# A change to a kernel

A Trainium2 kernel in Tile for eight cores. Each change is traced through the code before it is run; then its result is given, and at the end why.

## The inputs

From the reference program:

~~~python
kernel_name = 'mk_adaln_d1_jaxref_r8_904135'
~~~

The reference program's inputs, by name, type and shape, before any split over the cores:

~~~text
L0_attn_x: bfloat16 [4, 1024, 128]
L0_attn_W1: bfloat16 [128, 256]
L0_attn_b1: bfloat16 [256]
L0_attn_W2: bfloat16 [128, 256]
L0_attn_b2: bfloat16 [256]
L0_attn_conv_w: bfloat16 [256, 4]
L0_attn_conv_b: bfloat16 [256]
L0_attn_A_log: bfloat16 [256, 16]
L0_attn_x_proj_w: bfloat16 [256, 96]
L0_attn_dt_proj_w: bfloat16 [64, 256]
L0_attn_dt_proj_b: bfloat16 [256]
L0_attn_D_skip: bfloat16 [256]
L0_attn_Wo: bfloat16 [256, 128]
L0_attn_bo: bfloat16 [128]
L0_ffn_router_w: bfloat16 [8, 128]
L0_ffn_gate_w: bfloat16 [8, 352, 128]
L0_ffn_up_w: bfloat16 [8, 352, 128]
L0_ffn_down_w: bfloat16 [8, 128, 352]
L0_c: bfloat16 [4, 128]
L0_wmod: bfloat16 [128, 768]
~~~

## The kernel

This version passes the check below.

~~~python
import ml_dtypes
import numpy as np
from concourse import bass, mybir
from concourse.libnrt import PhysicalAddress, get_dma_mask_from_physical, logical_to_physical_core_id
BF = mybir.dt.bfloat16
F32 = mybir.dt.float32
F16 = mybir.dt.float16
OP = mybir.AluOpType
AF = mybir.ActivationFunctionType
GROUP = [list(range(8))]
DIRECT = 1
def input_shard_spec():
    batch = ("core_a", "core_b")
    every = ("core_a", "core_b", "hbm")
    return {
        "L0_attn_x": (batch, None, None),
        "L0_c": (batch, None),
        "L0_attn_W2": (None, "hbm"),
        "L0_attn_b2": ("hbm",),
        "L0_attn_A_log": ("hbm", None),
        "L0_attn_dt_proj_b": ("hbm",),
        "L0_attn_D_skip": ("hbm",),
        "L0_attn_dt_proj_w": (None, "hbm"),
        "L0_ffn_gate_w": (every, None, None),
        "L0_ffn_up_w": (every, None, None),
        "L0_ffn_down_w": (every, None, None),
    }
def some_engines(mask, n, skip=0):
    e = [i for i in range(16) if mask >> i & 1]
    return sum(1 << i for i in e[skip:skip + n])
def kernel(tc, ins, outs):
    nc = tc.nc
    V, S, G, P = nc.vector, nc.scalar, nc.gpsimd, nc.tensor
    inp = {k.replace("L0_attn_", "").replace("L0_ffn_", "").replace("L0_", ""): v for k, v in ins.items()}
    out = outs[0]
    bf = ml_dtypes.bfloat16
    eye = np.eye(128, dtype=np.float32)
    zst = np.zeros((128, 56), np.float32)
    zst[np.arange(128), 24 + np.arange(128) // 16] = 1
    k_eye = nc.inline_tensor(eye.astype(bf), "k_eye")
    k_small = nc.inline_tensor(np.concatenate([np.full((128, 128), 0.125), zst], 1).astype(bf), "k_small")
    with (
        tc.sbuf_pool(name="one", bufs=1) as one,
        tc.sbuf_pool(name="rot", bufs=4) as rot,
        tc.sbuf_pool(name="two", bufs=2) as two,
        tc.sbuf_pool(name="deep", bufs=6) as deep,
        tc.psum_pool(name="pm", bufs=3) as pm,
        tc.psum_pool(name="pb", bufs=1) as pb,
        tc.psum_pool(name="py", bufs=1) as py,
    ):
        def sb(shape, name, dt=BF):
            return one.tile(shape, dt, name=name)
        def ps2():
            return pm.tile([128, 2, 512], F32, name="mm")
        def ps():
            return ps2()[:, 0]
        warm = sb([128, 512], "warm")
        V.memset(warm[:], 0.0)
        pwarm = py.tile([128, 512], F32, name="y")
        def keep_warm(n):
            for _ in range(n):
                P.matmul(pwarm[:], lhsT=warm[:, 0:128], rhs=warm[:], start=True, stop=True)
        recv = [sb([128, 2, 256], f"recv{c}") for c in range(2)]
        gat = [sb([128, 2, 4, 2, 128], f"gat{c}") for c in range(2)]
        wmine = sb([128, 1088], "wmine")
        wall = sb([128, 8, 1088], "wall")
        for c in range(2):
            V.memset(gat[c][:].rearrange("p a b h f -> p (a b h f)").bitcast(F32), 0.0)
        V.memset(wmine[:, 960:1088], 0.0)
        with tc.collective(replica_groups=GROUP, shared_outs=[recv[0][:], recv[1][:], gat[0][:], gat[1][:], wall[:]], sems=5) as cc, \
                tc.manual_schedule(engines={mybir.EngineType.Activation, mybir.EngineType.PE, mybir.EngineType.DVE}):
            sems = cc.sems
            S.preload_act_table_set("natural_log_exp_and_others")
            xt = sb([128, 8, 128], "xt")
            x = inp["x"][0]
            for c in range(2):
                nc.sync.dma_start(xt[:, 4 * c:4 * c + 4], x[512 * c:512 * c + 512].rearrange("(p j) f -> p j f", j=4))
                if c == 0:
                    wmod = sb([128, 768], "wmod")
                    nc.sync.dma_start(wmod[:, 0:256], inp["wmod"][:, 0:256])
            ccol = sb([128, 1], "ccol")
            S.dma_start(ccol[:], inp["c"].rearrange("o d -> d o"))
            ident = sb([128, 128], "ident")
            S.dma_start(ident[:], k_eye[:])
            cwr = sb([1, 1024], "cwr")
            S.dma_start(cwr[:], inp["conv_w"].rearrange("d k -> (d k)").unsqueeze(0))
            W1 = sb([128, 2, 128], "W1")
            G.dma_start(W1[:], inp["W1"].rearrange("p (h d) -> p h d", h=2))
            alog = sb([128, 16], "alog")
            G.dma_start(alog[:], inp["A_log"][:, :])
            colb = sb([128, 8], "colb")
            cwd = sb([128, 2, 4], "cwd")
            nc.sync.dma_start(cwd[:], inp["conv_w"].rearrange("(h p) k -> p h k", h=2))
            nc.sync.dma_start(colb[:, 0:2], inp["b1"].rearrange("(h p) -> p h", h=2))
            nc.sync.dma_start(colb[:, 2:4], inp["conv_b"].rearrange("(h p) -> p h", h=2))
            wx = sb([128, 2, 96], "wx")
            nc.sync.dma_start(wx[:], inp["x_proj_w"].rearrange("(h p) c -> p h c", h=2))
            dtw = sb([64, 128], "dtw")
            nc.sync.dma_start(dtw[:], inp["dt_proj_w"][:, :])
            nc.sync.dma_start(colb[:, 5:6], inp["dt_proj_b"][:].unsqueeze(1))
            ksm = sb([128, 184], "ksm")
            nc.sync.dma_start(ksm[:], k_small[:])
            one8, zsel = ksm[:, 0:128], ksm[:, 128:184]
            W2 = sb([128, 128], "W2")
            nc.sync.dma_start(W2[:], inp["W2"][:, :])
            nc.sync.dma_start(colb[:, 4:5], inp["b2"][:].unsqueeze(1))
            nc.sync.dma_start(colb[:, 6:7], inp["D_skip"][:].unsqueeze(1))
            nc.sync.dma_start(wmod[:, 256:768], inp["wmod"][:, 256:768])
            gw = sb([88, 4, 128], "gw")
            uw = sb([88, 4, 128], "uw")
            dw = sb([128, 352], "dw")
            nc.sync.dma_start(gw[:], inp["gate_w"][0].rearrange("(t p) h -> p t h", p=88))
            nc.sync.dma_start(uw[:], inp["up_w"][0].rearrange("(t p) h -> p t h", p=88))
            nc.sync.dma_start(dw[:], inp["down_w"][0])
            rw = sb([8, 128], "rw")
            nc.sync.dma_start(rw[:], inp["router_w"][:, :])
            Wo = sb([128, 2, 128], "Wo")
            nc.sync.dma_start(Wo[:], inp["Wo"].rearrange("(h p) f -> p h f", p=128))
            bob = sb([128, 128], "bob")
            nc.sync.dma_start(bob[:], inp["bo"][:].unsqueeze(0).broadcast_to([128, 128]))
            own = (nc.sync.partition_id() & 1) * 128
            xres = sb([128, 4, 128], "xres")
            nc.sync.dma_start(xres[:], x.rearrange("(a p two) f -> p a (two f)", two=2, p=128)[:, :, bass.ds(own, 128)])
            half_v = nc.vector.partition_id() & 1
            half_p = nc.tensor.partition_id() & 1
            cst = sb([128, 4], "cst", F32)
            V.memset(cst[:, 0:1], 1e-5)
            V.memset(cst[:, 1:2], 1e-19)
            V.memset(cst[:, 2:3], 1.0)
            mhalf = sb([128, 4], "mhalf", F32)
            V.memset(mhalf[:], -0.5)
            eps5, eps19, onec = cst[:, 0:1], cst[:, 1:2], cst[:, 2:3]
            onesr = sb([1, 128], "onesr")
            V.memset(onesr[:], 1.0)
            hTe = sb([128, 514], "hTe")
            hTo = sb([128, 514], "hTo")
            for t in (hTe, hTo):
                V.memset(t[:, 0:2], 0.0)
            hb = sb([128, 8, 2, 514], "hb")
            G.memset(hb[:, :, :, 0:1], 0.0)
            L1 = sb([128, 2048], "L1")
            LA = sb([128, 2048], "LA")
            A = sb([128, 16], "A")
            Ae = sb([128, 16], "Ae", F32)
            L1v, LAv = L1[:].rearrange("p (a n) -> p a n", n=16), LA[:].rearrange("p (a n) -> p a n", n=16)
            for z in range(2):
                G.tensor_copy(L1v[:, z * 64:z * 64 + 64], ident[:, z * 64:z * 64 + 64].unsqueeze(2).broadcast_to([128, 64, 16]))
            sc = sb([128, 4], "sc", F32)
            schl = sb([128, 2], "schl")
            mods = sb([128, 8], "mods", F32)
            sa, ca1, sbm, cb1, gac, gbc = (mods[:, i:i + 1] for i in range(6))
            def silu_c():
                V.tensor_scalar(sc[:, 1:2], sc[:, 0:1], scalar1=1.0, scalar2=None, op0=OP.add)
                yield
                V.reciprocal(sc[:, 2:3], sc[:, 1:2])
                yield
                V.tensor_mul(sc[:, 3:4], sc[:, 2:3], ccol[:])
                yield
                V.tensor_copy(schl[:, 0:1], sc[:, 3:4])
                yield
                V.tensor_sub(schl[:, 1:2], sc[:, 3:4], schl[:, 0:1])
            def modcol(cols_):
                pmod = ps()
                for q, j in enumerate(cols_):
                    for z in range(2):
                        P.matmul(pmod[:, q:q + 1], lhsT=wmod[:, j * 128:(j + 1) * 128], rhs=schl[:, z:z + 1], start=(q == 0 and z == 0), stop=(z == 1), skip_group_check=True)
                return pmod
            st1 = sb([128, 8, 6], "st1", F32)
            mv1 = sb([128, 8, 2], "mv1", F32)
            rs1 = sb([128, 8], "rs1", F32)
            xh = sb([128, 8, 128], "xh")
            def stats(c, fill=()):
                fill = iter(fill)
                for j in range(c * 4, c * 4 + 4):
                    V.bn_stats(st1[:, j], xt[:, j])
                    next(fill, None)
                for j in range(c * 4, c * 4 + 4):
                    V.bn_aggr(mv1[:, j], st1[:, j])
                    next(fill, None)
                sl = slice(c * 4, c * 4 + 4)
                if c == 0:
                    S.activation(rs1[:, sl], mv1[:, sl, 1], AF.Ln, bias=eps5)
                    S.activation(rs1[:, sl], rs1[:, sl], AF.Exp, scale=-0.5)
                else:
                    G.tensor_scalar(rs1[:, sl], mv1[:, sl, 1], scalar1=1e-5, scalar2=None, op0=OP.add)
                    G.tensor_tensor(rs1[:, sl], rs1[:, sl], mhalf[:], op=OP.pow)
            def norm(c):
                for j in range(c * 4, c * 4 + 4):
                    V.tensor_scalar(xh[:, j], xt[:, j], scalar1=mv1[:, j, 0:1], scalar2=rs1[:, j:j + 1], op0=OP.subtract, op1=OP.mult)
            def streams(c):
                pt = ps()
                ptb = pt.bitcast(BF)
                for j in range(4):
                    P.transpose(ptb[:, j * 128:(j + 1) * 128], xh[:, c * 4 + j], ident[:])
                pv = ptb[:, 0:512].rearrange("d (a b p) -> d b a p", a=2, b=2)
                for par, dst in enumerate((hTe, hTo)):
                    dv = dst[:, 2 + 256 * c:258 + 256 * c].rearrange("d (p a) -> d a p", a=2)
                    if par == 0 or c == 1:
                        V.tensor_scalar(dv, pv[:, par], scalar1=ca1, scalar2=sa, op0=OP.mult, op1=OP.add)
                    else:
                        S.activation(dv, pv[:, par], AF.Identity, bias=sa, scale=ca1)
            W1k = sb([128, 2, 4, 128], "W1k")
            def w1k_rows():
                pc = ps2()
                for h in range(2):
                    P.matmul(pc[:, h], lhsT=onesr[:], rhs=cwr[:, h * 512:(h + 1) * 512], start=True, stop=True)
                return pc[:, 0], pc[:, 1]
            def w1k(h, pc):
                V.tensor_mul(W1k[:, h], pc.rearrange("p (d k) -> p k d", k=4), W1[:, h].unsqueeze(1).broadcast_to([128, 4, 128]))
            cols = sb([128, 8], "cols", F32)
            bc = sb([128, 2, 4], "bc", F32)
            fix = sb([128, 2, 3], "fix", F32)
            fixb = sb([128, 2, 4], "fixb")
            ub = sb([128, 2], "ub", F32)
            def bias_cols():
                V.tensor_mul(bc[:], cwd[:], colb[:, 0:2].unsqueeze(2).broadcast_to([128, 2, 4]))
                V.tensor_scalar(fix[:, :, 1], bc[:, :, 0], scalar1=-1.0, scalar2=None, op0=OP.mult)
                V.tensor_sub(fix[:, :, 2], fix[:, :, 1], bc[:, :, 1])
                V.tensor_add(ub[:], colb[:, 2:4], bc[:, :, 3])
                V.tensor_sub(fix[:, :, 0], fix[:, :, 2], bc[:, :, 2])
                V.tensor_sub(ub[:], ub[:], fix[:, :, 0])
                V.tensor_copy(fixb[:, :, 0:3], fix[:])
            b2c, dtb, Dc = cols[:, 4:5], cols[:, 5:6], cols[:, 6:7]
            diagD = sb([128, 128], "diagD")
            def late_cols():
                G.tensor_copy(cols[:, 4:7], colb[:, 4:7])
                G.tensor_scalar(diagD[:], ident[:], scalar1=Dc, scalar2=None, op0=OP.mult)
            def la_piece(z):
                (V if z == 0 else G).tensor_mul(LAv[:, z * 32:z * 32 + 32], L1v[:, z * 32:z * 32 + 32], A[:].unsqueeze(1).broadcast_to([128, 32, 16]))
            wxt = sb([64, 2, 128], "wxt")
            weff = sb([128, 2, 128], "weff")
            wbc = sb([128, 2, 2, 8, 16], "wbc")
            def fold_a():
                pt = ps()
                ptb = pt.bitcast(BF)
                for h in range(2):
                    P.transpose(ptb[0:64, h * 128:(h + 1) * 128], wx[:, h, 0:64], ident[:])
                V.tensor_copy(wxt[:], ptb[0:64, 0:256].rearrange("p (h f) -> p h f", h=2))
            def fold_b():
                pt = ps()
                for h in range(2):
                    P.matmul(pt[:, h * 128:(h + 1) * 128], lhsT=wxt[:, h], rhs=dtw[:], start=(h == 0), stop=True, skip_group_check=True)
                V.tensor_copy(weff[:], pt[:, 0:256].rearrange("p (h f) -> p h f", h=2))
            for h in range(2):
                G.tensor_copy(wbc[:, h], wx[:, h, 64:96].rearrange("p (b n) -> p b n", b=2).unsqueeze(2).broadcast_to([128, 2, 8, 16]))
            U = [sb([128, 2, 512], f"U{c}") for c in range(2)]
            gt = [sb([128, 512], f"gt{c}") for c in range(2)]
            D = [sb([128, 512], f"D{c}") for c in range(2)]
            ds_ = [sb([128, 256], f"ds{c}") for c in range(2)]
            du_ = [sb([128, 512], f"du{c}") for c in range(2)]
            lnd = [sb([128, 256], f"lnd{c}", F16) for c in range(2)]
            dup = [sb([128, 8, 2, 256], f"dup{c}") for c in range(2)]
            BC = [sb([128, 2, 2, 256], f"BC{c}") for c in range(2)]
            ve = [sb([128, 256], f"ve{c}") for c in range(2)]
            yg = [sb([128, 2, 256], f"yg{c}") for c in range(2)]
            taps = (((hTo, 2), (hTe, 1), (hTo, 1), (hTe, 0)), ((hTe, 1), (hTo, 1), (hTe, 0), (hTo, 0)))
            def conv(c, h):
                pu = ps()
                for par in range(2):
                    for k, (src, sh) in enumerate(taps[par]):
                        o = 2 + 256 * c - sh
                        P.matmul(pu[:, par * 256:par * 256 + 256], lhsT=W1k[:, h, k], rhs=src[:, o:o + 256], start=(par == 0 and k == 0), stop=(c == 1 and k == 3), skip_group_check=True)
                if c == 0:
                    P.matmul(pu[:, 0:2], lhsT=ident[:], rhs=fixb[:, h, 0:2], start=False, stop=True, skip_group_check=True)
                    P.matmul(pu[:, 256:257], lhsT=ident[:], rhs=fixb[:, h, 2:3], start=False, stop=True, skip_group_check=True)
                S.activation(U[c][:, h], pu, AF.Sigmoid, bias=ub[:, h:h + 1])
            def gates(c):
                pu = ps()
                for par, src in enumerate((hTe, hTo)):
                    P.matmul(pu[:, par * 256:par * 256 + 256], lhsT=W2[:], rhs=src[:, 2 + 256 * c:258 + 256 * c], start=(par == 0), stop=True, skip_group_check=True)
                S.activation(gt[c][:], pu, AF.Sigmoid, bias=b2c)
            def project(lhs, c, pz):
                for h in range(2):
                    P.matmul(pz, lhsT=lhs(h), rhs=U[c][:, h], start=(h == 0), stop=(h == 1))
            def front(c):
                pz = ps()
                project(lambda h: weff[:, h], c, pz)
                pbc = ps2()
                project(lambda h: wbc[:, h, 0], c, pbc[:, 0])
                project(lambda h: wbc[:, h, 1], c, pbc[:, 1])
                if c == 0:
                    keep_warm(9)
                m = two.tile([128, 512], F32, name="sm")
                V.tensor_scalar(m[:], pz, scalar1=dtb, scalar2=40.0, op0=OP.add, op1=OP.min)
                S.activation(m[:], m[:], AF.Exp)
                S.activation(m[:], m[:], AF.Ln, bias=onec)
                (V.tensor_copy if c == 0 else S.copy)(BC[c][:].rearrange("p a b t -> p b a t"), pbc[:].rearrange("p b (a t) -> p b a t", a=2))
                yield
                V.scalar_tensor_tensor(D[c][:], in0=pz, scalar=dtb, in1=m[:], op0=OP.add, op1=OP.max)
                V.tensor_add(ds_[c][:], D[c][:, 0:256], D[c][:, 256:512])
                V.tensor_mul(du_[c][:], D[c][:], U[c][:, bass.ds(half_v, 1), :].squeeze(1))
                for q in range(DIRECT if c == 0 else 0, 8):
                    for j in range(2):
                        i = q + 8 * j
                        nc.sync.dma_start(dup[c][:, q, j], du_[c][8 * i:8 * i + 8, 256:512].unsqueeze(1).broadcast_to([8, 16, 256]))
            def skip_terms(c):
                bcp = two.tile([128, 256], BF, name="bcp")
                V.tensor_mul(bcp[:], BC[c][:, 0, 0], BC[c][:, 0, 1])
                pc = ps()
                P.matmul(pc[:, 0:256], lhsT=one8, rhs=bcp[:], start=True, stop=True)
                yield
                V.tensor_mul(ve[c][:], du_[c][:, 0:256], pc[:, 0:256])
            def unit_front(c, q):
                a2 = deep.tile([128, 2, 256], F32, name="a2")
                gae = deep.tile([128, 2, 2, 256], BF, name="gae")
                direct = c == 0 and q < DIRECT
                if q == 0:
                    S.activation(lnd[c][:], du_[c][:, 0:256], AF.Ln, bias=eps19)
                def select(pp, lo, terms):
                    for ti, (L, rhs) in enumerate(terms):
                        for j in range(2):
                            g0 = 64 * j
                            lt = slice((q + 8 * j) * 128, (q + 8 * j + 1) * 128)
                            P.matmul(pp[:, j, lo:lo + 256], lhsT=L[g0:g0 + 64, lt], rhs=rhs[g0:g0 + 64], start=(lo == 0 and ti == 0), stop=(ti == len(terms) - 1), skip_group_check=True)
                py_, px = ps2(), ps2()
                if direct:
                    select(px, 0, ((L1, du_[c][:, 256:512]),))
                    S.copy(dup[c][:, q], px[:, :, 0:256])
                    px = ps2()
                select(py_, 0, ((LA, D[c][:, 256:512]), (L1, lnd[c][:])))
                S.activation(gae[:, 0], py_[:, :, 0:256], AF.Exp)
                select(px, 0, ((LA, ds_[c][:]),))
                select(px, 256, ((LA, D[c][:, 0:256]),))
                S.activation(a2[:], px[:, :, 0:256], AF.Exp)
                S.activation(gae[:, 1], px[:, :, 256:512], AF.Exp)
                return a2, gae
            def bcast(ap):
                return ap.unsqueeze(1).broadcast_to([128, 2, 256])
            def unit_mul(c, q, a2, gae):
                bb = rot.tile([128, 2, 256], BF, name="bb")
                ge = rot.tile([128, 2, 2, 256], BF, name="ge")
                (G if q % 2 else V).tensor_mul(bb[:], dup[c][:, q], bcast(BC[c][:, 1, 0]))
                V.tensor_mul(ge[:], gae[:], BC[c][:, 0].unsqueeze(2).broadcast_to([128, 2, 2, 256]))
                return bb, ge
            def unit_b(bb, ge):
                b2 = pb.tile([128, 512], F32, name="b2")
                for z in range(2):
                    P.matmul(b2[:], lhsT=ident[:], rhs=(ge[:, 0] if z else bb[:]).rearrange("p j t -> p (j t)"), start=(z == 0), stop=(z == 1))
                return b2
            def unit_scan(c, q, a2, ge, b2):
                hc = rot.tile([128, 2, 2, 256], BF, name="hc")
                for j in range(2):
                    init = 0.0 if c == 0 else hb[:, q, j, 256:257]
                    V.tensor_tensor_scan(hb[:, q, j, 256 * c + 1:256 * c + 257], a2[:, j], b2[:, j * 256:(j + 1) * 256], init, OP.mult, OP.add)
                G.tensor_mul(hc[:, 1], hb[:, q, :, 256 * c + 1:256 * c + 257], bcast(BC[c][:, 1, 1]))
                V.tensor_mul(hc[:, 0], hb[:, q, :, 256 * c:256 * c + 256], ge[:, 1])
                return hc
            def unit_y(c, q, hc, ypsum):
                for j in range(2):
                    o = 32 * (q // 4) + 64 * j
                    z0 = 24 - 8 * (q % 4)
                    P.matmul(ypsum[o:o + 32, :], lhsT=zsel[:, z0:z0 + 32], rhs=hc[:, :, j], start=(q % 4 == 0), stop=False, skip_group_check=True)
            def finish_y(c, ypsum):
                P.matmul(ypsum[:], lhsT=diagD[:], rhs=U[c][:, bass.ds(half_p, 1), :].squeeze(1), start=False, stop=False, skip_group_check=True)
                P.matmul(ypsum[:, 0:256], lhsT=ident[:], rhs=ve[c][:], start=False, stop=True, skip_group_check=True)
                V.tensor_mul(yg[c][:].rearrange("p a t -> p (a t)"), ypsum[:], gt[c][:])
            def exchange(c):
                for arm in tc.SwitchCoreId([mybir.EngineType.Pool], n=128):
                    ph = arm.pa.phys
                    rank = arm.logical % 8
                    base = arm.logical - rank
                    tr = []
                    for j in (0, 1):
                        d = logical_to_physical_core_id(base + (rank & ~1) + j, 0, trn_type="TRN2")
                        pa = PhysicalAddress.from_phys(d)
                        m = get_dma_mask_from_physical(ph, d)
                        tr.append(bass.RemoteDMATransfer(dma_engine_mask=some_engines(m, 8, 8 * j), srcs=[yg[c][:, j]], dsts=[bass.Dst(recv[c][:, rank & 1, :], rid=pa.rid, pnc=pa.pnc, write_sem=sems[c].sem)], alu_op=bass.HOSTGEN_ALU_COPY))
                    cc.remote_dma_fused(tr)
                cc.wait_inc(sems[c], 16, acquire=[recv[c][:]])
            gab = sb([128, 2, 128], "gab", F32)
            gWo = sb([128, 2, 128], "gWo")
            xr2 = sb([128, 4, 128], "xr2", F32)
            gbo = sb([128, 128], "gbo", F32)
            onesq = sb([128, 128], "onesq", F32)
            dg = sb([128, 2, 128], "dg", F32)
            idf = sb([128, 128], "idf", F32)
            def clamp():
                G.tensor_copy(idf[:], ident[:])
                G.memset(onesq[:], 1.0)
                pmod = modcol((3, 4, 2, 5))
                yield
                V.tensor_copy(mods[:, 2:3], pmod[:, 0:1])
                V.tensor_scalar(mods[:, 3:4], pmod[:, 1:2], scalar1=1.0, scalar2=None, op0=OP.add)
                raw = sb([128, 2], "graw", F32)
                sg = sb([128, 2], "gsgn", F32)
                V.tensor_copy(raw[:], pmod[:, 2:4])
                V.tensor_scalar(sg[:], raw[:], scalar1=0.0, scalar2=2.0, op0=OP.is_ge, op1=OP.mult)
                V.scalar_tensor_tensor(raw[:], in0=raw[:], scalar=-1.0, in1=raw[:], op0=OP.mult, op1=OP.max)
                V.tensor_scalar(raw[:], raw[:], scalar1=0.25, scalar2=None, op0=OP.max)
                V.scalar_tensor_tensor(mods[:, 4:6], in0=sg[:], scalar=-1.0, in1=raw[:], op0=OP.add, op1=OP.mult)
                for z in range(2):
                    G.tensor_scalar(dg[:, z], idf[:], scalar1=mods[:, 4 + z:5 + z], scalar2=None, op0=OP.mult)
                yield
                pg = ps()
                P.matmul(pg[:, 0:256], lhsT=onesq[:], rhs=dg[:].rearrange("p a f -> p (a f)"), start=True, stop=True)
                S.copy(gab[:].rearrange("p a f -> p (a f)"), pg[:, 0:256])
                G.tensor_mul(gWo[:], Wo[:], gab[:, 0].unsqueeze(1).broadcast_to([128, 2, 128]))
                G.tensor_mul(gbo[:], bob[:], gab[:, 0])
                G.tensor_add(xr2[:], xres[:], gbo[:].unsqueeze(1).broadcast_to([128, 4, 128]))
            rwT = sb([128, 8], "rwT", F32)
            def expert_weights():
                pt = ps()
                ptb = pt.bitcast(BF)
                for a, w in enumerate((gw, uw)):
                    for t in range(4):
                        P.transpose(ptb[:, a * 352 + t * 88:a * 352 + t * 88 + 88], w[:, t], ident[0:88, 0:88])
                S.copy(wmine[:, 0:704], ptb[:, 0:704])
                pt = ps()
                ptb = pt.bitcast(BF)
                for t, n in enumerate((128, 128, 96)):
                    P.transpose(ptb[0:n, t * 128:(t + 1) * 128], dw[:, t * 128:t * 128 + n], ident[:])
                P.transpose(ptb[:, 384:392], rw[:], ident[0:8, 0:8])
                S.copy(wmine[:, 704:960], ptb[:, 0:256])
                S.copy(wmine[0:96, 960:1088], ptb[0:96, 256:384])
                S.copy(rwT[:], ptb[:, 384:392])
                inc = cc.remote_dma_broadcast_einops(wall[:], wmine[:], remote_sem=sems[4], repeat="R p f -> S p R f")
                cc.wait_inc(sems[4], inc, acquire=[wall[:]])
            x2 = [sb([128, 2, 128], f"x2{c}", F32) for c in range(2)]
            h2T = [sb([128, 256], f"h2T{c}") for c in range(2)]
            xw = [sb([128, 8, 256], f"xw{c}") for c in range(2)]
            def router(c):
                po = ps()
                for tt in range(2):
                    for h in range(2):
                        P.matmul(po[:, tt * 128:(tt + 1) * 128], lhsT=recv[c][:, h, tt * 128:(tt + 1) * 128], rhs=gWo[:, h], start=(tt == 0 and h == 0), stop=(h == 1), skip_group_check=True)
                yield
                V.tensor_add(x2[c][:], po[:, 0:256].rearrange("p (a f) -> p a f", a=2), xr2[:, 2 * c:2 * c + 2])
                st = rot.tile([128, 2, 6], F32, name="st2")
                mv = rot.tile([128, 2, 2], F32, name="mv2")
                rs = rot.tile([128, 2], F32, name="rs2")
                for tt in range(2):
                    V.bn_stats(st[:, tt], x2[c][:, tt])
                    V.bn_aggr(mv[:, tt], st[:, tt])
                G.tensor_scalar(rs[:], mv[:, :, 1], scalar1=1e-5, scalar2=None, op0=OP.add)
                G.tensor_tensor(rs[:], rs[:], mhalf[:, 0:2], op=OP.pow)
                yield
                xn = two.tile([128, 2, 128], F32, name="xn")
                for tt in range(2):
                    V.tensor_scalar(xn[:, tt], x2[c][:, tt], scalar1=mv[:, tt, 0:1], scalar2=rs[:, tt:tt + 1], op0=OP.subtract, op1=OP.mult)
                yield
                pt = ps()
                for tt in range(2):
                    P.transpose(pt[:, tt * 128:(tt + 1) * 128], xn[:, tt], idf[:])
                yield
                h2f = two.tile([128, 256], F32, name="h2f")
                V.tensor_scalar(h2f[:], pt[:, 0:256], scalar1=cb1, scalar2=sbm, op0=OP.mult, op1=OP.add)
                V.tensor_copy(h2T[c][:], h2f[:])
                yield
                pl = ps()
                for tt in range(2):
                    P.matmul(pl[:, tt * 8:(tt + 1) * 8], lhsT=h2f[:, tt * 128:(tt + 1) * 128], rhs=rwT[:], start=(tt == 0), stop=True, skip_group_check=True)
                yield
                l = rot.tile([128, 2, 8], F32, name="lg")
                mx = rot.tile([128, 2, 8], F32, name="mx")
                e = rot.tile([128, 2, 8], F32, name="e")
                sm = rot.tile([128, 2, 1], F32, name="smx")
                wk = rot.tile([128, 2, 8], BF, name="wk")
                V.tensor_copy(l[:], pl[:, 0:16].rearrange("p (a f) -> p a f", a=2))
                for tt in range(2):
                    V.max(mx[:, tt], l[:, tt])
                V.tensor_sub(e[:], l[:], mx[:, :, 0:1].broadcast_to([128, 2, 8]))
                yield
                if c == 0:
                    S.activation(e[:], e[:], AF.Exp)
                else:
                    th = rot.tile([128, 2, 8], F32, name="th")
                    S.activation(th[:], e[:], AF.Tanh, scale=0.5)
                    V.tensor_scalar(e[:], th[:], scalar1=-1.0, scalar2=1.0, op0=OP.mult, op1=OP.add)
                    V.reciprocal(e[:], e[:])
                    V.scalar_tensor_tensor(e[:], in0=th[:], scalar=1.0, in1=e[:], op0=OP.add, op1=OP.mult)
                yield
                V.reduce_sum(sm[:], e[:], axis=mybir.AxisListType.X)
                V.reciprocal(sm[:], sm[:])
                for tt in range(2):
                    V.scalar_tensor_tensor(e[:, tt], in0=l[:, tt], scalar=mx[:, tt, 1:2], in1=e[:, tt], op0=OP.is_ge, op1=OP.mult)
                    V.tensor_scalar(wk[:, tt], e[:, tt], scalar1=sm[:, tt], scalar2=None, op0=OP.mult)
                yield
                for ep in range(4):
                    pw = ps()
                    for z in range(2):
                        for tt in range(2):
                            P.matmul(pw[:, z * 256 + tt * 128:z * 256 + (tt + 1) * 128], lhsT=wk[:, tt, 2 * ep + z:2 * ep + z + 1].broadcast_to([128, 128]), rhs=ident[:], start=(z == 0 and tt == 0), stop=True, skip_group_check=True)
                    ws = two.tile([128, 2, 256], BF, name="ws")
                    S.copy(ws[:].rearrange("p a f -> p (a f)"), pw)
                    V.tensor_mul(xw[c][:, 2 * ep:2 * ep + 2], ws[:], h2T[c][:].unsqueeze(1).broadcast_to([128, 2, 256]))
            def moe(c):
                acc = py.tile([128, 512], F32, name="y")
                units = [((e, 0), (e, 1)) for e in range(8)]
                units = [u for e in range(0, 8, 2) for u in (units[e], units[e + 1], ((e, 2), (e + 1, 2)))]
                def down(u, n, hm, first):
                    for j, (e, t) in enumerate(u):
                        for tt in range(2):
                            P.matmul(acc[:, tt * 128:(tt + 1) * 128], lhsT=hm[0:n, j * 256 + tt * 128:j * 256 + (tt + 1) * 128], rhs=wall[0:n, e, 704 + t * 128:832 + t * 128], start=(first and j == 0 and tt == 0), stop=False, skip_group_check=True)
                queue = []
                for ui, u in enumerate(units):
                    yield
                    n = 96 if u[0][1] == 2 else 128
                    gu = ps2()
                    gp, up = gu[:, 0], gu[:, 1]
                    for base, pp, rhs in ((0, gp, lambda e: h2T[c][:]), (352, up, lambda e: xw[c][:, e])):
                        for j, (e, t) in enumerate(u):
                            P.matmul(pp[0:n, j * 256:(j + 1) * 256], lhsT=wall[:, e, base + t * 128:base + t * 128 + n], rhs=rhs(e), start=(j == 0), stop=True, skip_group_check=True)
                    sg = rot.tile([128, 512], BF, name="sg")
                    S.activation(sg[0:n], gp[0:n], AF.Silu)
                    hm = rot.tile([128, 512], BF, name="hm")
                    if ui % 3 == 2:
                        us = two.tile([128, 512], BF, name="us")
                        S.copy(us[0:n], up[0:n])
                        V.tensor_mul(hm[0:n], sg[0:n], us[0:n])
                    else:
                        V.tensor_mul(hm[0:n], sg[0:n], up[0:n])
                    queue.append((u, n, hm, ui == 0))
                    if len(queue) > 2:
                        down(*queue.pop(0))
                for a in queue:
                    down(*a)
                fin = two.tile([128, 2, 128], BF, name="fin")
                f32 = two.tile([128, 2, 128], F32, name="fin32")
                V.tensor_mul(f32[:], acc[:, 0:256].rearrange("p (a f) -> p a f", a=2), gab[:, 1].unsqueeze(1).broadcast_to([128, 2, 128]))
                V.tensor_add(fin[:], f32[:], x2[c][:])
                for arm in tc.SwitchCoreId([mybir.EngineType.Pool], n=512):
                    ph = arm.pa.phys
                    rank = arm.logical % 8
                    base = arm.logical - rank
                    d = logical_to_physical_core_id(base, arm.node_id_4, trn_type="TRN2")
                    pa = PhysicalAddress.from_phys(d)
                    m = get_dma_mask_from_physical(ph, d)
                    cc.remote_dma_fused([
                        bass.RemoteDMATransfer(dma_engine_mask=some_engines(m, 4, 4 * tt), srcs=[fin[:, tt]], dsts=[bass.Dst(gat[c][:, tt, rank // 2, rank % 2, :], rid=pa.rid, pnc=pa.pnc, write_sem=sems[2 + c].sem)], alu_op=bass.HOSTGEN_ALU_COPY)
                        for tt in range(2)
                    ])
                    if rank == 0:
                        cc.wait_inc(sems[2 + c], 64, acquire=[gat[c][:]])
                o = out.rearrange("b (c a p h) f -> c p a b (h f)", c=2, a=2, p=128, h=2)[c]
                for tt in range(2):
                    nc.sync.dma_start(out=o[:, tt], in_=gat[c][:, tt].rearrange("p b h f -> p b (h f)"))
            S.activation(sc[:, 0:1], ccol[:], AF.Exp, scale=-1.0)
            keep_warm(6)
            stats(0, silu_c())
            S.activation(Ae[:], alog[:], AF.Exp)
            S.preload_act_table_set("sigmoid_and_others")
            G.tensor_scalar(A[:], Ae[:], scalar1=-1.0, scalar2=-3e38, op0=OP.mult, op1=OP.max)
            pmod = modcol((0, 1))
            rows = w1k_rows()
            keep_warm(3)
            norm(0)
            V.tensor_copy(mods[:, 0:1], pmod[:, 0:1])
            V.tensor_scalar(mods[:, 1:2], pmod[:, 1:2], scalar1=1.0, scalar2=None, op0=OP.add)
            w1k(0, rows[0])
            streams(0)
            w1k(1, rows[1])
            bias_cols()
            late_cols()
            fold_a()
            keep_warm(2)
            stats(1)
            conv(0, 0)
            fold_b()
            for z in range(4):
                la_piece(z)
            conv(0, 1)
            S.preload_act_table_set("natural_log_exp_and_others")
            cl = clamp()
            next(cl)
            next(cl)
            f0 = front(0)
            next(f0)
            list(f0)
            norm(1)
            units = [(c, q) for c in range(2) for q in range(8)]
            fr, md = {}, {}
            yp = [py.tile([128, 512], F32, name="y")]
            r0 = router(0)
            def conv_b():
                conv(1, 0)
                conv(1, 1)
            plan = {0: [0], 1: [1], 2: [2, 3], 3: [4], 4: [5, 6], 5: [7]}
            for i in range(8, 16):
                plan.setdefault(i if i < 10 else i - 1 if i < 13 else i - 2, []).append(i)
            f1, k0, k1 = front(1), skip_terms(0), skip_terms(1)
            extra = {
                2: [lambda: streams(1), lambda: next(k0)],
                3: [lambda: list(k0), lambda: list(cl)],
                5: [lambda: S.preload_act_table_set("sigmoid_and_others"), conv_b],
                6: [lambda: gates(0), lambda: gates(1), lambda: S.preload_act_table_set("natural_log_exp_and_others")],
                7: [lambda: next(f1)],
                9: [lambda: next(k1)],
                10: [expert_weights, lambda: list(k1)],
                13: [lambda: (next(r0), next(r0))],
                14: [lambda: (next(r0), next(r0))],
                15: [lambda: (next(r0), next(r0))],
                16: [lambda: (next(r0), next(r0))],
                17: [lambda: list(r0)],
            }
            bbs, b2s, hcs = {}, {}, {}
            for st in range(16 + 3):
                if 0 <= st - 2 < 16:
                    b2s[st - 2] = unit_b(*bbs[st - 2])
                if 0 <= st - 3 < 16:
                    c, q = units[st - 3]
                    unit_y(c, q, hcs[st - 3], yp[c])
                if st == 8:
                    list(f1)
                for i in plan.get(st, ()):
                    fr[i] = unit_front(*units[i])
                if st == 2:
                    hcs[0] = unit_scan(*units[0], fr[0][0], bbs[0][1], b2s[0])
                if 0 <= st - 1 < 16:
                    bbs[st - 1] = unit_mul(*units[st - 1], *fr[st - 1])
                if 0 < st - 2 < 16:
                    i = st - 2
                    hcs[i] = unit_scan(*units[i], fr[i][0], bbs[i][1], b2s[i])
                if st - 3 in (7, 15):
                    finish_y(c, yp[c])
                    exchange(c)
                    if c == 0:
                        yp.append(py.tile([128, 512], F32, name="y"))
                for fn in extra.get(st, ()):
                    fn()
            S.preload_act_table_set("silu_and_others")
            m0, r1, m1 = moe(0), router(1), moe(1)
            done = False
            n = 0
            for _ in m0:
                n += 1
                if n > 5:
                    next(r1, None)
            list(r1)
            list(m1)
~~~

## The check

Each version is built for the chip and then run in the instruction-level simulator with its race detector on. The run must end, and the outputs must be finite and agree with the reference within bounds. A version can fail by a data race, a semaphore race, a deadlock, NaN or inf, wrong values, a read of memory that it has not written, or a refusal by the build. The simulator fills memory that was never written with NaN and refuses most reads of bytes that still belong to an earlier tile. Tile gives a tile its slot at its first write; tiles of one tag take their slots in the order in which the code first writes them, while other ready work may be reordered; a deadlock over slots is found when the kernel is built.

## Change 1, to the kernel above

~~~diff
--- before.py
+++ after.py
@@ -419,7 +419,8 @@
             h2T = [sb([128, 256], f"h2T{c}") for c in range(2)]
             xw = [sb([128, 8, 256], f"xw{c}") for c in range(2)]
             def router(c):
-                po = ps()
+                rps = ps if c == 0 else lambda: pb.tile([128, 512], F32, name="b2")
+                po = rps()
                 for tt in range(2):
                     for h in range(2):
                         P.matmul(po[:, tt * 128:(tt + 1) * 128], lhsT=recv[c][:, h, tt * 128:(tt + 1) * 128], rhs=gWo[:, h], start=(tt == 0 and h == 0), stop=(h == 1), skip_group_check=True)
@@ -438,7 +439,7 @@
                 for tt in range(2):
                     V.tensor_scalar(xn[:, tt], x2[c][:, tt], scalar1=mv[:, tt, 0:1], scalar2=rs[:, tt:tt + 1], op0=OP.subtract, op1=OP.mult)
                 yield
-                pt = ps()
+                pt = rps()
                 for tt in range(2):
                     P.transpose(pt[:, tt * 128:(tt + 1) * 128], xn[:, tt], idf[:])
                 yield
@@ -446,7 +447,7 @@
                 V.tensor_scalar(h2f[:], pt[:, 0:256], scalar1=cb1, scalar2=sbm, op0=OP.mult, op1=OP.add)
                 V.tensor_copy(h2T[c][:], h2f[:])
                 yield
-                pl = ps()
+                pl = rps()
                 for tt in range(2):
                     P.matmul(pl[:, tt * 8:(tt + 1) * 8], lhsT=h2f[:, tt * 128:(tt + 1) * 128], rhs=rwT[:], start=(tt == 0), stop=True, skip_group_check=True)
                 yield
@@ -476,44 +477,50 @@
                     V.tensor_scalar(wk[:, tt], e[:, tt], scalar1=sm[:, tt], scalar2=None, op0=OP.mult)
                 yield
                 for ep in range(4):
+                    if ep:
+                        yield
                     pw = ps()
                     for z in range(2):
                         for tt in range(2):
                             P.matmul(pw[:, z * 256 + tt * 128:z * 256 + (tt + 1) * 128], lhsT=wk[:, tt, 2 * ep + z:2 * ep + z + 1].broadcast_to([128, 128]), rhs=ident[:], start=(z == 0 and tt == 0), stop=True, skip_group_check=True)
-                    ws = two.tile([128, 2, 256], BF, name="ws")
+                    ws = rot.tile([128, 2, 256], BF, name="bb")
                     S.copy(ws[:].rearrange("p a f -> p (a f)"), pw)
                     V.tensor_mul(xw[c][:, 2 * ep:2 * ep + 2], ws[:], h2T[c][:].unsqueeze(1).broadcast_to([128, 2, 256]))
-            def moe(c):
-                acc = py.tile([128, 512], F32, name="y")
-                units = [((e, 0), (e, 1)) for e in range(8)]
-                units = [u for e in range(0, 8, 2) for u in (units[e], units[e + 1], ((e, 2), (e + 1, 2)))]
-                def down(u, n, hm, first):
-                    for j, (e, t) in enumerate(u):
-                        for tt in range(2):
-                            P.matmul(acc[:, tt * 128:(tt + 1) * 128], lhsT=hm[0:n, j * 256 + tt * 128:j * 256 + (tt + 1) * 128], rhs=wall[0:n, e, 704 + t * 128:832 + t * 128], start=(first and j == 0 and tt == 0), stop=False, skip_group_check=True)
-                queue = []
-                for ui, u in enumerate(units):
-                    yield
-                    n = 96 if u[0][1] == 2 else 128
-                    gu = ps2()
-                    gp, up = gu[:, 0], gu[:, 1]
-                    for base, pp, rhs in ((0, gp, lambda e: h2T[c][:]), (352, up, lambda e: xw[c][:, e])):
-                        for j, (e, t) in enumerate(u):
-                            P.matmul(pp[0:n, j * 256:(j + 1) * 256], lhsT=wall[:, e, base + t * 128:base + t * 128 + n], rhs=rhs(e), start=(j == 0), stop=True, skip_group_check=True)
-                    sg = rot.tile([128, 512], BF, name="sg")
-                    S.activation(sg[0:n], gp[0:n], AF.Silu)
-                    hm = rot.tile([128, 512], BF, name="hm")
-                    if ui % 3 == 2:
-                        us = two.tile([128, 512], BF, name="us")
-                        S.copy(us[0:n], up[0:n])
-                        V.tensor_mul(hm[0:n], sg[0:n], us[0:n])
-                    else:
-                        V.tensor_mul(hm[0:n], sg[0:n], up[0:n])
-                    queue.append((u, n, hm, ui == 0))
-                    if len(queue) > 2:
-                        down(*queue.pop(0))
-                for a in queue:
-                    down(*a)
+            quads = [[(e, 0), (e, 1), (e + 1, 0), (e + 1, 1)] for e in range(0, 8, 2)]
+            groups = [quads[0], quads[1], [(e, 2) for e in range(4)], quads[2], quads[3], [(e, 2) for e in range(4, 8)]]
+            sgs, hms, accs = {}, {}, {}
+            def half_matmuls(tile, k, base, rhs):
+                n = 96 if k % 3 == 2 else 128
+                for j, (e, t) in enumerate(groups[k]):
+                    P.matmul(tile[0:n, j // 2, (j % 2) * 256:(j % 2) * 256 + 256], lhsT=wall[:, e, base + t * 128:base + t * 128 + n], rhs=rhs(e), start=(j % 2 == 0), stop=True, skip_group_check=True)
+                return n
+            def moe_g(c, k):
+                gp = ps2()
+                n = half_matmuls(gp, k, 0, lambda e: h2T[c][:])
+                sg = deep.tile([128, 2, 512], BF, name="gae")
+                S.activation(sg[0:n], gp[0:n], AF.Silu)
+                sgs[c, k] = sg
+            def moe_u(c, k, via=False):
+                up = ps2()
+                n = half_matmuls(up, k, 352, lambda e: xw[c][:, e])
+                hm = rot.tile([128, 2, 512], BF, name="ge")
+                if via:
+                    us = rot.tile([128, 2, 512], BF, name="hc")
+                    S.copy(us[0:n], up[0:n])
+                    up = us
+                V.tensor_mul(hm[0:n], sgs[c, k][0:n], up[0:n])
+                hms[c, k] = hm
+            def moe_down(c, k):
+                if k == 0:
+                    accs[c] = py.tile([128, 512], F32, name="y")
+                acc, hm = accs[c], hms[c, k]
+                n = 96 if k % 3 == 2 else 128
+                for j, (e, t) in enumerate(groups[k]):
+                    for tt in range(2):
+                        o = (j % 2) * 256 + tt * 128
+                        P.matmul(acc[:, tt * 128:(tt + 1) * 128], lhsT=hm[0:n, j // 2, o:o + 128], rhs=wall[0:n, e, 704 + t * 128:832 + t * 128], start=(k == 0 and j == 0 and tt == 0), stop=False, skip_group_check=True)
+            def moe_out(c):
+                acc = accs[c]
                 fin = two.tile([128, 2, 128], BF, name="fin")
                 f32 = two.tile([128, 2, 128], F32, name="fin32")
                 V.tensor_mul(f32[:], acc[:, 0:256].rearrange("p (a f) -> p a f", a=2), gab[:, 1].unsqueeze(1).broadcast_to([128, 2, 128]))
@@ -586,11 +593,19 @@
                 7: [lambda: next(f1)],
                 9: [lambda: next(k1)],
                 10: [expert_weights, lambda: list(k1)],
-                13: [lambda: (next(r0), next(r0))],
-                14: [lambda: (next(r0), next(r0))],
-                15: [lambda: (next(r0), next(r0))],
-                16: [lambda: (next(r0), next(r0))],
-                17: [lambda: list(r0)],
+                12: [lambda: next(r0)],
+                13: [lambda: next(r0)],
+                14: [lambda: next(r0)],
+                15: [lambda: next(r0)],
+                16: [lambda: next(r0)],
+            }
+            mids = {
+                12: [lambda: next(r0)],
+                14: [lambda: next(r0)],
+                15: [lambda: next(r0)],
+                16: [lambda: next(r0), lambda: S.preload_act_table_set("silu_and_others"), lambda: moe_g(0, 0), lambda: keep_warm(2)],
+                17: [lambda: moe_g(0, 1), lambda: next(r0), lambda: next(r0)],
+                18: [lambda: moe_g(0, 2), lambda: next(r0), lambda: next(r0, None)],
             }
             bbs, b2s, hcs = {}, {}, {}
             for st in range(16 + 3):
@@ -603,6 +618,8 @@
                     list(f1)
                 for i in plan.get(st, ()):
                     fr[i] = unit_front(*units[i])
+                for fn in mids.get(st, ()):
+                    fn()
                 if st == 2:
                     hcs[0] = unit_scan(*units[0], fr[0][0], bbs[0][1], b2s[0])
                 if 0 <= st - 1 < 16:
@@ -617,13 +634,41 @@
                         yp.append(py.tile([128, 512], F32, name="y"))
                 for fn in extra.get(st, ()):
                     fn()
-            S.preload_act_table_set("silu_and_others")
-            m0, r1, m1 = moe(0), router(1), moe(1)
-            done = False
-            n = 0
-            for _ in m0:
-                n += 1
-                if n > 5:
-                    next(r1, None)
+            r1 = router(1)
+            moe_g(0, 3)
+            moe_u(0, 0)
+            moe_g(0, 4)
+            moe_u(0, 1)
+            moe_down(0, 0)
+            moe_g(0, 5)
+            moe_u(0, 2)
+            moe_down(0, 1)
+            moe_u(0, 3)
+            moe_down(0, 2)
+            next(r1)
+            next(r1)
+            moe_u(0, 4)
+            next(r1)
+            next(r1)
+            moe_down(0, 3)
+            next(r1)
+            next(r1)
+            moe_u(0, 5)
+            moe_g(1, 0)
+            moe_down(0, 4)
+            next(r1)
+            moe_g(1, 1)
+            moe_down(0, 5)
+            next(r1)
+            moe_out(0)
+            next(r1)
+            moe_g(1, 2)
             list(r1)
-            list(m1)
+            for k in range(6):
+                moe_u(1, k, via=k % 2 == 1)
+                if k + 3 < 6:
+                    moe_g(1, k + 3)
+                if k > 0:
+                    moe_down(1, k - 1)
+            moe_down(1, 5)
+            moe_out(1)
~~~

### Trace

1. The hunks, in order.
 - `router`: `rps` picks `ps` (pool `pm`, tag "mm") for c=0 and a `pb` tile (tag "b2", bufs=1) for c=1. It serves `po`, `pt` and `pl`.
 - `router` tail: a `yield` before ep 1..3, and `ws` moves from `two` "ws" to `rot` "bb".
 - `moe` is split into `moe_g` (SBUF tag "gae"), `moe_u` (tags "ge", "hc"), `moe_down` (tag "y") and `moe_out`, over six groups of four (e, t) pairs.
 - `extra` 12..16 and the new `mids` 12, 14..18 place router steps, a table preload, `moe_g(0, 0..2)` and `keep_warm(2)`.
 - The stage loop calls `mids` after `plan`.
 - The tail is a hand-ordered list of MoE and router(1) steps.

2. `rps` for c=1. Each "b2" tile is one bank. Its last earlier user is `unit_b` of unit 15 at st=17, scanned in the same stage. Router(1) writes `po` in its first `next` and DVE reads it in the second. `pt` is written in the fourth and read in the fifth; `pl` in the sixth and read in the seventh. Could a one-slot pool hold two live tiles? Each is read before the next is first written, so it cannot. PSUM remains 3×2 + 1 + 1 = 8 banks.

3. Generator counts. The yields of `router` are: po, rs, xn, pt, h2f, pl, subtract, exp, wk (nine), then three between ep values, twelve in all. The thirteenth `next` ends it.
 - r0: st 12 takes 1 (mids) and 2 (extra); st 13 takes 3; st 14 takes 4 and 5; st 15 takes 6 and 7; st 16 takes 8 (mids) and 9 (extra); st 17 takes 10 and 11; st 18 takes 12 and 13.
 - The thirteenth is `next(r0, None)`, so StopIteration is absorbed, and ep 0..3 are all issued before `moe_u(0, 0)`.
 - r1: 1..6 in three pairs, then 7, 8, 9, and `list(r1)` runs the rest. All of `xw[1]` precedes `moe_u(1, 0)`.

4. Does the activation table match? Router(0)'s Exp runs in `next` number 8, in mids 16 just before `preload_act_table_set("silu_and_others")`. `plan` puts units 13..15 at keys 11, 12 and 13, so no unit Exp follows. Router(1) uses Tanh under the silu set, as the old order also had it.

5. `moe_g(0, 0)` at st=16 reads `h2T[0]`, written in r0's fifth `next` (extra 14), and `wall`, acquired in `expert_weights` at st=10. Both writers come first. `po` of r0 at st=12 reads `recv[0]`, acquired by `exchange(0)` at st=10.

6. SBUF tags. "gae" is [128,2,2,256] BF, 2048 bytes a partition, and `sg` as [128,2,512] BF is the same. "ge" and "hc" match `hm` and `us`, and "bb" matches `ws`.
 - "gae" has six slots. `sg(0,0)` is the 17th tile and reuses unit 10's, long consumed. `sg(1,0)` is the seventh sg and needs `moe_u(0,0)`, issued earlier.
 - "ge" has four slots. `hm(0,0)` needs unit 12's slot, and `hm(0,4)` needs `moe_down(0,0)`, issued before it.
 - "hc" is used in the second half only, after all of `unit_y`.
 No order here runs backwards.

7. Group indices. Group 0 is [(0,0),(0,1),(1,0),(1,1)]: j//2 picks the bank and (j%2)*256 the column, with start at j%2==0, so each bank gets one clear. Group 2 is [(0,2)..(3,2)] with n=96: gate columns 256..351, up columns 608..703, down columns 960..1087. `moe_down` reads `hm[0:n, j // 2, o:o + 128]`, the matching layout. The single start on `acc` clears the bank's bits once, and the second tt overwrites where the bit is clear, as the Trainium skill's PSUM page describes. Multiplication takes one PSUM input. These are legal.

8. Tag "y" in `py`, bufs=1. The tiles in order of first write are `pwarm` (first `keep_warm(6)`), `yp[0]` (`unit_y` at st=3), `yp[1]` (first written at st=11), `accs[0]`, `accs[1]`. In the old code the calls of `keep_warm` are 6, 3, 2 and the 9 inside `front(0)`, all before the stage loop. So every access of `pwarm` preceded `yp[0]`'s first write.

9. The new mids 16 holds `lambda: keep_warm(2)`. Which tile does it write? `keep_warm` issues `P.matmul(pwarm[:], ...)`, and `pwarm = py.tile([128, 512], F32, name="y")` is bound once at the top and never rebound. `py_` in `unit_front` is another name. At st=16 this is therefore a write to the first tile of tag "y", whose only slot by then must hold `yp[1]`, in mid accumulation for units 8..15.

10. What does that mean for slots? A tile's release depends on all its accessors. `pwarm` is now last accessed by the PE matmuls at st=16. `yp[0]`'s first write, `unit_y(0, 0, ...)` at st=3, is on PE and needs the one slot of "y" released by `pwarm`. PE is listed in `manual_schedule(engines={Activation, PE, DVE})`, so its instructions keep code order: the st=3 matmul is ahead of the st=16 one. The st=3 write waits for the release, and the release waits for a matmul behind it on the same engine. Is there a second slot or another tile to break the cycle? `py` has bufs=1 and PSUM is full at eight banks, so no.

11. Remaining places. `accs[0]` is first written after `exchange(1)`, whose yg multiply reads `yp[1]` at st=18. `accs[1]` is first written after `moe_out(0)`. Those orders run forwards. The "mm" rotation has each `gp` and `up` read by the next ACT or DVE instruction.

12. Weighing: the router counts, tables, shapes and the other tags hold. The one fault is `keep_warm(2)` at st=16, which extends `pwarm`'s life past two later tiles of a one-slot tag. It is fixed by program order and occurs on every schedule. Were the write let through instead, its start=True matmul would overwrite `yp[1]`'s partial sums and give wrong values, but the slot cycle is met first, at build. The forecast is a deadlock over slots.

Verdict before the run: it deadlocks (chance of passing: 4 in 100).

### Result

The version deadlocked.

~~~text
concourse.bass_interp.DeadlockException: Deadlock detected!
Tile y_432 (needed by I-528, InstMatmult from kernel.py::352) is waiting for a slot of tag 'y' (without tag= or offset=, a tile's tag is its name) of pool 'py' (bufs=1); all of that tag's slots are held by y_117.
If the tiles on a line above must be live at the same time, raise bufs= for their tag or give some of them another tag.
Core 0, ins I-529, InstMatmult from kernel.py::352 deadlocked waiting for instruction I-528, InstMatmult from kernel.py::352 to start in instruction I-529
Core 0, ins I-534, InstMatmult from kernel.py::314 deadlocked waiting for instruction I-529, InstMatmult from kernel.py::352 to start in instruction I-534
Core 0, ins I-535, InstMatmult from kernel.py::314 deadlocked waiting for instruction I-534, InstMatmult from kernel.py::314 to start in instruction I-535
Core 0, ins I-536, InstMatmult from kernel.py::314 deadlocked waiting for instruction I-535, InstMatmult from kernel.py::314 to start in instruction I-536
Core 0, ins I-538, InstActivation from kernel.py::321 deadlocked waiting for instruction I-536, InstMatmult from kernel.py::314 to complete in instruction I-538
Core 0, ins I-538, InstActivation from kernel.py::321 deadlocked waiting for instruction I-537, InstMatmult from kernel.py::314 to complete in instruction I-538
Core 0, ins I-539, InstMatmult from kernel.py::314 deadlocked waiting for instruction I-534, InstMatmult from concourse/kernel
~~~

## Trying a fix

Steps 9 and 10 found it: y_117 is `pwarm`, y_432 is `yp[0]`, and I-528 at kernel.py::352 is its first `unit_y` matmul. The message is cut off. The repair gives only the late `keep_warm(2)` a fresh "mm" tile, since the earlier calls precede `yp[0]`.

~~~diff
--- before.py
+++ after.py
@@ -58,7 +58,7 @@
         V.memset(warm[:], 0.0)
         pwarm = py.tile([128, 512], F32, name="y")
-        def keep_warm(n):
+        def keep_warm(n, dst=None):
             for _ in range(n):
-                P.matmul(pwarm[:], lhsT=warm[:, 0:128], rhs=warm[:], start=True, stop=True)
+                P.matmul(pwarm[:] if dst is None else dst, lhsT=warm[:, 0:128], rhs=warm[:], start=True, stop=True)
         recv = [sb([128, 2, 256], f"recv{c}") for c in range(2)]
         gat = [sb([128, 2, 4, 2, 128], f"gat{c}") for c in range(2)]
@@ -604,5 +604,5 @@
                 14: [lambda: next(r0)],
                 15: [lambda: next(r0)],
-                16: [lambda: next(r0), lambda: S.preload_act_table_set("silu_and_others"), lambda: moe_g(0, 0), lambda: keep_warm(2)],
+                16: [lambda: next(r0), lambda: S.preload_act_table_set("silu_and_others"), lambda: moe_g(0, 0), lambda: keep_warm(2, ps())],
                 17: [lambda: moe_g(0, 1), lambda: next(r0), lambda: next(r0)],
                 18: [lambda: moe_g(0, 2), lambda: next(r0), lambda: next(r0, None)],
~~~

The last access of `pwarm` is again ahead of the first `unit_y`, so the slot of "y" is freed for `yp[0]`. The new "mm" tile waits only for a tile whose readers stand earlier in the code, and nobody reads its product. It adds no bank: PSUM stays at eight. The orders of "gae", "ge", "hc", "bb" and "b2" also run forwards. What remains is a fault in the rewritten MoE tail that the deadlock hid. Chance of passing: 88 in 100.

The patched version passed the check.

The run confirms that two late matmuls in a tile of their own end the slot cycle, and that the rewritten MoE tail holds beside them in the simulator; the patched version was not run on a chip. The patch cures the fault and keeps `keep_warm(2)` in mids 16. It gives up one turn of the three "mm" slots there. No hunk was tested alone.

## Why change 1 failed

The rule comes from Tile's slot allocation: a tile gives up its slot only after its last accessor, wherever in the code that stands. With bufs=1, where the last use of one tile and the first write of the next stand on one engine in manual order, the use has to come first, or the engine waits for itself. Before the change, the calls `keep_warm(6)`, `(3)`, `(2)` and the `(9)` in `front(0)` all stood ahead of the stage loop, which protected `yp[0]`.

On a chip. The build stops while the instructions are being ordered, so no program exists and nothing reaches a chip.

The trace in hindsight. Steps 8 to 10 decided it: `pwarm` is never rebound, the call in mids 16 extends its life past the first writes of `yp[0]` and `yp[1]`, and PE keeps code order against a one-slot tag.

One detail is misplaced: step 11 gives the `yg` multiply to `exchange(1)`, but it stands in `finish_y`, called just before, so the order that step 11 claims still holds. The recount of steps 2 to 4 and 6 holds: twelve yields and a thirteenth `next` in `router`, units 13..15 at keys 11, 12 and 13, eight PSUM banks, and unit 10's "gae" slot for the 17th tile.

The patched version keeps the other edits, and its pass agrees with steps 2 to 7 and with the orders that step 11 claims, for the edits taken together and in the simulator. The overwrite of `yp[1]` that step 12 names as the alternative was not run, and the patched version does not have it, because the late matmuls write a "mm" tile.

To carry over. When a change adds a late call to a helper that writes a tile bound once at the top, list the later tiles of that tile's tag. With bufs=1, a use that stands after the next tile's first write on the same engine in manual order closes a cycle over the slot.
